# A change to a kernel

A Trainium2 kernel in raw Bass. Each change is traced through the code before it is run; then its result is given, and at the end why.

## The inputs

From the reference program:

~~~python
kernel_name = 'mk_decoder_postln_d1_seqx_r8_ef5c97'
~~~

The reference program's inputs, by name, type and shape:

~~~text
x: float32 [32, 128, 128]
ctx_1024: float32 [32, 77, 128]
L0_attn_in_proj_w: float32 [772, 128]
L0_attn_conv_w: float32 [512, 1, 4]
L0_attn_conv_b: float32 [512]
L0_attn_norm_w: float32 [256]
L0_attn_out_proj_w: float32 [128, 256]
L0_attn_dt_bias: float32 [4]
L0_attn_A_log: float32 [4]
L0_attn_D_param: float32 [4]
L0_xattn_Wq: float32 [128, 128]
L0_xattn_bq: float32 [128]
L0_xattn_Wk: float32 [128, 128]
L0_xattn_bk: float32 [128]
L0_xattn_Wv: float32 [128, 128]
L0_xattn_bv: float32 [128]
L0_ffn_keys: float32 [16, 128]
L0_ffn_w1: float32 [16, 512, 128]
L0_ffn_b1: float32 [16, 512]
L0_ffn_w2: float32 [16, 128, 512]
L0_ffn_b2: float32 [16, 128]
L0_ffn_rw: float32 [16, 128]
L0_ffn_rb: float32 [16]
~~~

## The kernel

This version passes the check below. Parts that the changes do not touch are left out, as marked.

~~~python
from contextlib import ExitStack
import numpy as np
import concourse.bass as bass
from concourse import mybir
F32 = mybir.dt.float32
F32R = mybir.dt.float32r
F16 = mybir.dt.float16
BF16 = mybir.dt.bfloat16
I32 = mybir.dt.int32
U32 = mybir.dt.uint32
ALU = mybir.AluOpType
ACT = mybir.ActivationFunctionType
AX_X = mybir.AxisListType.X
P = 128
SEQS, L, D = 32, 128, 128
TOKENS = SEQS * L
LC = 77
HEADS, HD = 4, 64
INNER = HEADS * HD
CONV = INNER + 2 * P
TAPS = 4
E, TOPK, FF = 16, 4, 512
NF = FF // P
EPS = 1e-5
GT = 4
GROUPS = SEQS // GT
# ... lines 27 to 38 stand in the diff
SKIP_DST = 1 << 20
NORM_FACT = float(1.0 / np.sqrt(np.float32(D)))
N_CONST = 21
N_WEIGHTS = 21
N_SCALED = 9
N_PLAN = 16
def decoder_layer(nc, x, xT, ctxT, in_wT, conv_w, conv_b, norm_w, out_wT, dt_bias, a_log, d_param,
                  wq, bq, wk, bk, wv, bv, keysT, w1T, b1T, w2T, b2, rwT, rb, out):
    with ExitStack() as ctx:
        def sb(name, shape, dt=F32):
            return ctx.enter_context(nc.sbuf_tensor(name, shape, dt))
        def bank(name):
            return ctx.enter_context(nc.psum_tensor(name, [P, 512], F32))
        sems = {}
        def sem(name):
            if name not in sems:
                sems[name] = ctx.enter_context(nc.semaphore(name))
            return sems[name]
        def wait(eng, name, count):
            if not (isinstance(count, int) and count <= 0):
# ... lines 59 to 61 left out
                wait(eng, name, 16 * g + 16)
            else:
                wait(eng, name, 8 * (g - p) + 16)
        rows_dram = nc.dram_tensor("rows_dram", [E * REGION + STEP, ROW_W], F32).ap()
        parts_dram = nc.dram_tensor("parts_dram", [TOPK * TOKENS, D], F32).ap()
        x2_dram = nc.dram_tensor("x2_dram", [SEQS, L, D], F32).ap()
        ident = sb("ident", [P, P])
        ident16 = sb("ident16", [P, P], F16)
        causal = sb("causal", [P, P])
        after = sb("after", [P, P], F32R)
        before16 = sb("before16", [P, P], BF16)
        ones16 = sb("ones16", [P, P], BF16)
        ones = sb("ones", [P, P])
        unscale16 = sb("unscale16", [2, P], F16)
# ... lines 76 to 82 stand in the diff
        eps4 = sb("eps4", [P, GT])
        pad_rows = sb("pad_rows", [P, HALVES, ROW_W])
        conv_hi = sb("conv_hi", [P, TAPS, CONV], F32R)
        conv_lo = sb("conv_lo", [P, TAPS, CONV], F32R)
        z_hi = sb("z_hi", [P, INNER], F32R)
        z_lo = sb("z_lo", [P, INNER], F32R)
        convb = sb("convb", [P, 4])
        convb_half = sb("convb_half", [P, 4])
        out_wn = sb("out_wn", [P, 2, D])
        normw = sb("normw", [P, 2])
        dcol = sb("dcol", [P, 2])
        d_diag = sb("d_diag", [P, 2, P])
        dtb = sb("dtb", [P, HEADS])
        alog = sb("alog", [P, HEADS])
# ... lines 97 to 116 left out
        used = {"at": 0}
        def take(*shape):
            n = int(np.prod(shape))
            v = arena[:, used["at"]:used["at"] + n]
            used["at"] += n
            assert used["at"] <= ARENA, used["at"]
            if len(shape) == 2:
                v = v.rearrange("p (a b) -> p a b", b=shape[1])
            if len(shape) == 3:
                v = v.rearrange("p (a b c) -> p a b c", b=shape[1], c=shape[2])
            return v
        in_w = take(CONV + INNER + HEADS)
        conv_wb = take(TAPS, CONV)
        conv_f = take(TAPS, CONV)
        z_half = take(INNER)
        xT_all = take(SEQS, L)
        dtw = take(8, SEQS * HEADS)
        after_f = take(P)
        before_f = take(P)
        out_w = take(2, D)
        wv_s = take(D)
        bv_s = take(D)
        b2_lo = xT_all[0:1, E:E + E // 2, :].rearrange("p e d -> p (e d)").bitcast(F16)
        b2_stage = xT_all[0:1, 0:E, :].rearrange("p e d -> p (e d)")
        used["at"] = 0
        x_tok = [take(GT, D) for _ in range(2)]
        ctx_s = [take(GT, LC + 1) for _ in range(2)]
        th = [take(GTOK) for _ in range(2)]
        xbc = take(4, GTOK)
        z_gate = take(GT, INNER)
        xdt = take(GT, INNER)
        cb_masked = take(GT, L)
        decay = [take(HEADS, L) for _ in range(2)]
        gatedT = take(GT, 2, P)
        res1 = take(GT, D)
        x1 = [take(GT, D) for _ in range(2)]
        junk = take(INNER)
        kT_s = take(GT, LC)
        used["at"] = 0
        xg = [take(HALVES, ROW_W) for _ in range(ROWS_RING)]
# ... lines 157 to 163 stand in the diff
        parts = [take(TOPK, GT * D) for _ in range(2)]
        total = [take(GT, D) for _ in range(2)]
        y_out = [take(GT, D) for _ in range(2)]
        dta = sb("dta", [P, 3, SEQS * HEADS])
        dta_g = [sb(f"dta_g{p}", [P, 3, GT * HEADS]) for p in range(2)]
        xT_g = [sb(f"xT_g{p}", [P, GT, L]) for p in range(2)]
        x_hi = [sb(f"x_hi{p}", [P, GT, PADT], F32R) for p in range(2)]
        x_lo = [sb(f"x_lo{p}", [P, GT, PADT], F32R) for p in range(2)]
        adt_hi = sb("adt_hi", [P, 2 * HEADS, L], F32R)
        adt_lo = sb("adt_lo", [P, 2 * HEADS, L], F32R)
        x1T_s = sb("x1T_s", [P, GTOK])
        qT_s = sb("qT_s", [P, GTOK])
        v_s = sb("v_s", [P, GT, D])
        prob = sb("prob", [P, GT, LC])
# ... lines 178 to 206 left out
        cnt = sb("cnt", [1, E])
        n_steps = sb("n_steps", [1, E])
        last_step = sb("last_step", [1, E])
        step_ef = sb("step_ef", [1, STEPS])
        steps_before = sb("steps_before", [1, STEPS])
        row_f = sb("row_f", [1, STEPS])
        step_row = sb("step_row", [1, STEPS], I32)
        step_e = sb("step_e", [1, STEPS], I32)
# ... lines 215 to 217 left out
        turn_ps = [banks[p][:, 0:STEP].bitcast(F16).rearrange("p (a b) -> p a b", a=2) for p in range(2)]
# ... lines 219 to 239 left out
        def group_loop(eng, parts_of, schedule=SCHEDULE):
            def iteration(g, p):
                for part, lag in schedule:
                    if part not in parts_of or isinstance(g, int) and not 0 <= g - lag < GROUPS:
# ... lines 244 to 253 left out
        def _(sp):
            for q in range(4):
                n = SEQS // 4
                sp.dma_start(xT_all[:, n * q:n * q + n, :],
                             xT[:, n * L * q:n * L * (q + 1)].rearrange("d (s l) -> d s l", l=L)
                             ).then_inc(sem("xT_loaded"), 16)
            def load_x(g, p):
                wait(sp, "x_lo", g - 1)
                sp.dma_start(xT_g[p][:, :, :], xT3[:, bass.ds(GT * g, GT), :]).then_inc(sem(f"xT_loaded{p}"), 16)
                wait(sp, "res1", GT * (g - 1))
                sp.dma_start(x_tok[p], x[bass.ds(GT * g, GT), :, :].rearrange("s l d -> l s d")
                             ).then_inc(sem(f"x_loaded{p}"), 16)
            def load_ctx(g, p):
                wait(sp, "v_proj", g - 1)
                wait(sp, "k_proj", g - 1)
                sp.dma_start(ctx_s[p][:, :, 0:LC],
                             ctxT[:, bass.ds(GT * g, GT), :]).then_inc(sem(f"ctx_loaded{p}"), 16)
            def load_w1(c, p):
                for n in range(2):
                    wait(sp, "w1_low", 2 * c + n - 1)
                    sp.dma_start(w1_stage[n][:, :], w1T[:, bass.ds(2 * c + n, 1), :].rearrange("d e f -> d (e f)")
                                 ).then_inc(sem(f"w1_loaded{n}"), 16)
            sp.wait_ge(sem("dt_proj"), 1)
            sp.dma_start(b2_stage, b2).then_inc(sem("b2_loaded"), 16)
            xT3 = xT.rearrange("d (s l) -> d s l", l=L)
            sp.wait_ge(sem("conv_low"), 1)
            sp.wait_ge(sem("z_low"), 1)
            sp.wait_ge(sem("dt_split"), 3)
            sp.wait_ge(sem("b2_low"), 1)
            sp.dma_start(b2_16[1:2, :, :].rearrange("p e d -> p (e d)"), b2_lo).then_inc(sem("b2_split"), 16)
            sp.wait_ge(sem("b2_split"), 16)
            sp.wait_ge(sem("masks"), 2)
            sp.wait_ge(sem("scaled"), N_SCALED)
            group_loop(sp, {"load_x": load_x, "load_w1": load_w1, "load_ctx": load_ctx})
            sp.wait_ge(sem("plan"), N_PLAN)
            for p in range(2):
                sp.wait_ge(sem(f"rows_sent{p}"), 16 * GT * TOPK * GROUPS // 2 + 16)
            with sp.Fori(0, E) as e:
                at = sp.value_load(pad_at[0:1, bass.ds(e, 1)], min_val=0, max_val=E * REGION - STEP)
                sp.dma_start(rows_dram[bass.ds(at, STEP), :].rearrange("(i p) w -> p i w", p=P),
                             pad_rows[:, :, :]).then_inc(sem("padded"), 16)
            sp.wait_ge(sem("padded"), 16 * E)
            def load_rows(j, b):
                at = sp.value_load(step_row[0:1, bass.ds(j, 1)], min_val=0, max_val=E * REGION)
                sp.dma_start(xg[b], rows_dram[bass.ds(at, STEP), :].rearrange("(i p) w -> p i w", p=P)
                             ).then_inc(sem(f"xg_loaded{b}"), 16)
            for b in range(ROWS_RING):
# ... lines 301 to 310 stand in the diff
            def load_parts(i):
                for p in range(2):
                    wait(sp, f"normed{p}", i)
                    sp.dma_start(x2_back[p], x2_dram[bass.ds(GT * (2 * i + p), GT), :, :].rearrange("s l d -> l s d")
                                 ).then_inc(sem(f"parts_loaded{p}"), 16)
                    for k in range(TOPK):
                        sp.dma_start(parts[p][:, k, :].rearrange("p (t d) -> p t d", d=D),
                                     parts_v[:, k, bass.ds(GT * (2 * i + p), GT), :]
                                     ).then_inc(sem(f"parts_loaded{p}"), 16)
            load_parts(0)
            with sp.Fori(1, GROUPS // 2) as i:
                load_parts(i)
            for p in range(2):
                sp.wait_ge(sem(f"stored{p}"), 16 * (GROUPS // 2))
        @block.gpsimd
        def _(pool):
# ... lines 327 to 329 left out
            pool.memset(pad_rows[:, :, :], 0.0).then_inc(sem("const0"), 1)
            pool.memset(upto[:, :, :], 1.0).then_inc(sem("const0"), 1)
            c = sem("constants")
            pool.memset(ones16[:, :], 1.0).then_inc(c, 1)
            pool.memset(unscale16[:, :], 1.0 / W_SCALE).then_inc(c, 1)
            pool.memset(minus_half[:, :], -0.5).then_inc(c, 1)
            pool.memset(eps4[:, :], EPS).then_inc(c, 1)
            pool.memset(carry16[1][:, :], 0.0).then_inc(c, 1)
            for p in range(2):
                pool.memset(x_hi[p][:, :, :].bitcast(F32), 0.0).then_inc(c, 1)
                pool.memset(x_lo[p][:, :, :].bitcast(F32), 0.0).then_inc(c, 1)
            pool.iota(iota_e[:, :], [[1, E]], base=0, channel_multiplier=0,
                      allow_small_or_imprecise_dtypes=True).then_inc(c, 1)
            pool.iota(region_of[:, :], [[REGION, E]], base=0, channel_multiplier=0,
# ... lines 344 to 350 stand in the diff
            pool.wait_ge(sem("const0"), 5)
            for m in (ident, ident16):
                pool.affine_select(out=m[:, :], in_=m[:, :], compare_op=ALU.not_equal, fill=1.0, base=0,
                                   pattern=[[-1, P]], channel_multiplier=1).then_inc(c, 1)
            pool.affine_select(out=causal[:, :], in_=ones[:, :], compare_op=ALU.is_ge, fill=0.0, base=0,
                               pattern=[[1, P]], channel_multiplier=-1).then_inc(c, 1)
            pool.affine_select(out=after_f, in_=ones[:, :], compare_op=ALU.is_gt, fill=0.0, base=0,
                               pattern=[[-1, P]], channel_multiplier=1).then_inc(c, 1)
            pool.affine_select(out=before_f, in_=ones[:, :], compare_op=ALU.is_gt, fill=0.0, base=0,
                               pattern=[[1, P]], channel_multiplier=-1).then_inc(c, 1)
            pool.affine_select(out=upto[:, :, :], in_=upto[:, :, :], compare_op=ALU.is_ge, fill=0.0, base=0,
                               pattern=[[1, E], [-1, E]], channel_multiplier=0).then_inc(c, 1)
            pool.iota(pad_rows[:, :, DST_COL:DST_COL + 1].bitcast(I32), [[0, HALVES]], base=SKIP_DST,
                      channel_multiplier=0).then_inc(c, 1)
# ... lines 365 to 371 left out
                                   ).then_inc(sem("x_lo"), 1)
            def spread_adt(g, p, h):
                wait(pool, "dta_g", g + 1)
                wait(pool, "seg", GT * g + 2 * h)
                gate()
                for n, dst in ((1, adt_hi), (2, adt_lo)):
                    col = dta_g[p][:, n, 2 * HEADS * h:2 * HEADS * (h + 1)]
                    pool.affine_select(out=dst[:, :, :], in_=col.unsqueeze(2).to_broadcast([P, 2 * HEADS, L]),
                                       compare_op=ALU.is_ge, fill=0.0, base=0,
                                       pattern=[[0, 2 * HEADS], [1, L]], channel_multiplier=-1
                                       ).then_inc(sem("adt"), 1)
            def inv_sqrt(n, src, name_in, count, name_out, done_count):
                wait(pool, name_in, count)
                pool.tensor_tensor(var_e[n][:, :], src, eps4[:, :], ALU.add).then_inc(sem(name_out + "_e"), 1)
# ... lines 386 to 393 stand in the diff
            def norm_a(g, p):
                inv_sqrt(0, mv[0][:, :, 1], "mv0", g + 1, "rstd0", g + 1)
            def norm_b(b, p):
                inv_sqrt(1, mv[1][:, :, 1], "mv1", b + 1, "rstd1", b + 1)
            def send_rows(c_, p, t):
                wait(pool, "pos", c_ + 1)
                wait(pool, "row_copies", c_ + 1)
                wait(pool, "row_w", c_ + 1)
                wait(pool, "row_dst", c_ + 1)
                gate()
                for k in range(TOPK):
                    n = TOPK * t + k
                    pool.indirect_dma_start(rows_dram, bass.IndirectOffsetOnAxis(ap=pos[p][:, n:n + 1], axis=0),
                                            rows[p][:, t, k, :], None).then_inc(sem(f"rows_sent{p}"), 16)
# ... lines 408 to 412 left out
            limit = pool.to_reg(TOPK * TOKENS - 1)
            def send_parts(j, b):
                pool.wait_ge(sem("y_scaled"), HALVES * (j + 1))
                gate()
                for i in range(HALVES):
                    dst = xg[b][:, i, DST_COL:DST_COL + 1].bitcast(U32)
                    pool.indirect_dma_start(parts_dram, bass.IndirectOffsetOnAxis(ap=dst, axis=0),
                                            y_s[b % Y_RING][:, i, :], None, bounds_check=limit, oob_is_err=False
                                            ).then_inc(sem(f"parts_sent{b % Y_RING}"), 16)
            with pool.Fori(0, STEPS // ROWS_RING) as i:
                for b in range(ROWS_RING):
                    send_parts(ROWS_RING * i + b, b)
# ... lines 425 to 429 left out
        def _(act):
# ... lines 431 to 540 left out
            def row_high(c, p):
# ... lines 542 to 545 left out
                act.dma_start(x2_dram[bass.ds(GT * c, GT), :, :].rearrange("s l d -> l s d"), x2[p][:, :, :]
                              ).then_inc(sem(f"x2_stored{p}"), 16)
            def w1_high(c, p):
                for n in range(2):
                    wait_load(act, f"w1_loaded{n}", c, None)
                    act.activation(w1_hi[:, bass.ds(2 * c + n, 1), :, :].rearrange("p e f m -> p (e f m)"),
                                   w1_stage[n][:, :], ACT.Copy, scale=W_SCALE).then_inc(sem("w1_high"), 1)
            def top_exp(c, p):
# ... lines 554 to 557 left out
                act.activation(rows[p][:, :, 1:TOPK, 0:D],
                               rows[p][:, :, 0:1, 0:D].to_broadcast([P, GT, TOPK - 1, D]), ACT.Copy
# ... lines 560 to 565 left out
            def gelus(j, p, b):
                ex = act.value_load(step_e[0:1, bass.ds(j, 1)], min_val=0, max_val=E - 1)
                wait(act, "down", j - 1)
                for f in range(NF):
                    act.wait_ge(sem("up"), 2 * j + f // 2 + 1)
                    hb = banks[2 + 2 * p + f // 2]
                    act.activation(hid[p][:, f, :], hb[:, (f % 2) * STEP:(f % 2 + 1) * STEP], ACT.Gelu,
                                   bias=b1_s[:, bass.ds(ex, 1), f:f + 1].rearrange("p e f -> p (e f)"),
# ... lines 574 to 577 left out
            with act.Fori(1, STEPS // 2) as i:
                for p in range(2):
                    gelus(2 * i + p, p, 0)
            with act.Fori(0, GROUPS // 2) as i:
                for p in range(2):
                    act.wait_ge(sem(f"normed{p}"), i + 1)
                    act.dma_start(out[bass.ds(GT * (2 * i + p), GT), :, :].rearrange("s l d -> l s d"), y_out[p]
                                  ).then_inc(sem(f"stored{p}"), 16)
        @block.vector
        def _(dve):
# ... lines 588 to 593 left out
            v.tensor_tensor(dt3[:, 0, :, :], dtv, dtb[:, :].unsqueeze(1).to_broadcast([P, SEQS, HEADS]), ALU.add
# ... lines 595 to 600 left out
            v.scalar_tensor_tensor(conv_f, conv_wb, 0.5, in_w[:, INNER:INNER + CONV].unsqueeze(1).to_broadcast(
                [P, TAPS, CONV]), ALU.mult, ALU.mult).then_inc(sem("conv_full"), 1)
            dve.wait_ge(sem("dt_exp"), 1)
            v.tensor_scalar(dtw[:, 3, :], dtw[:, 2, :], 1.0, None, ALU.add).then_inc(sem("dt_onep"), 1)
            v.tensor_scalar(z_half, in_w[:, 0:INNER], 0.5, None, ALU.mult).then_inc(sem("z_full"), 1)
            dve.wait_ge(sem("dt_onep"), 1)
            v.tensor_scalar(dtw[:, 5, :], dtw[:, 3, :], -1.0, None, ALU.add).then_inc(sem("dt_log"), 1)
# ... lines 608 to 619 left out
            v.tensor_tensor(dtw[:, 7, :], dtw[:, 5, :], dtw[:, 6, :], ALU.add).then_inc(sem("dt_log"), 1)
            dve.wait_ge(sem("dt_log"), 7)
            v.scalar_tensor_tensor(dta[:, 0, :], dtw[:, 0, :], 0.0, dtw[:, 7, :], ALU.max, ALU.add
# ... lines 623 to 625 left out
            v.scalar_tensor_tensor(dt3[:, 1, :, :], dta[:, 0, :].rearrange("p (s h) -> p s h", h=HEADS), -1.0,
                                   a_exp[:, :].unsqueeze(1).to_broadcast([P, SEQS, HEADS]), ALU.mult, ALU.mult
# ... lines 628 to 645 left out
            v.scalar_tensor_tensor(route_w[:, :], keys_s[:, :], 2.0, rw_s[:, :], ALU.mult, ALU.add).then_inc(s, 1)
# ... lines 647 to 655 left out
            def group_dt(g, p):
                wait(dve, "adt", 4 * (g - 1))
                v.tensor_copy(dta_g[p][:, :, :], dta[:, :, bass.ds(GT * HEADS * g, GT * HEADS)]
                              ).then_inc(sem("dta_g"), 1)
            def silu(c):
                def run(g, p):
                    wait(dve, "conv_tanh", 4 * g + c + 1)
                    v.scalar_tensor_tensor(xbc[:, c, :], th[c % 2], 1.0, xbc[:, c, :], ALU.add, ALU.mult
                                           ).then_inc(sem("xbc"), 1)
                return run
            def z_gates(h):
                def run(g, p):
                    wait(dve, "z_tanh", 2 * g + h + 1)
                    zz = z_gate[:, 2 * h:2 * h + 2, :].rearrange("p t n -> p (t n)")
                    v.scalar_tensor_tensor(zz, zz, 1.0, front[h][:, :], ALU.add, ALU.mult
                                           ).then_inc(sem("z_gate"), 1)
                return run
            def times_dt(g, p):
                wait(dve, "dta_g", g + 1)
                wait(dve, "y", GT * g)
                for h in range(2):
                    wait(dve, "x_turned", 2 * g + h + 1)
                    dtc = dta_g[p][:, 0, 2 * HEADS * h:2 * HEADS * (h + 1)]
                    v.tensor_tensor(xdt[:, 2 * h:2 * h + 2, :].rearrange("p t (h n) -> p (t h) n", n=HD),
                                    front[h][:, :].rearrange("p (a n) -> p a n", n=HD),
                                    dtc.unsqueeze(2).to_broadcast([P, 2 * HEADS, HD]), ALU.mult
                                    ).then_inc(sem("xdt"), 1)
            def mask_cb(g, p):
                wait(dve, "cb", g + 1)
                v.tensor_tensor(cb_masked, mids[0][:, :].rearrange("p (t l) -> p t l", t=GT),
                                causal[:, :].unsqueeze(1).to_broadcast([P, GT, L]), ALU.mult
                                ).then_inc(sem("cb_masked"), 1)
            def mix(t):
                def run(g, p):
                    wait(dve, "cb_masked", g + 1)
                    wait(dve, "decay", GT * g + t + 1)
                    v.tensor_tensor(decay[t % 2], decay[t % 2],
                                    cb_masked[:, t:t + 1, :].to_broadcast([P, HEADS, L]), ALU.mult
# ... lines 694 to 719 left out
            def residual1(g, p):
# ... lines 721 to 723 left out
                for t in range(GT):
                    v.scalar_tensor_tensor(res1[:, t, :], mids[1][:, t * D:(t + 1) * D], rstd[2][:, t:t + 1],
                                           x_tok[p][:, t, :], ALU.mult, ALU.add).then_inc(sem("res1"), 1)
# ... lines 727 to 731 left out
            def v_out(b, p):
                wait(dve, "v_proj", b + 1)
                wait(dve, "attended", b)
                v.tensor_tensor(v_s[0:LC, :, :], late[0][0:LC, :].rearrange("p (t d) -> p t d", t=GT),
                                bv_n[0:LC, :].unsqueeze(1).to_broadcast([LC, GT, D]), ALU.add
                                ).then_inc(sem("v"), 1)
            def row_max(b, p):
                wait(dve, "scores", b + 1)
                wait(dve, "prob", GT * b)
                v.tensor_reduce(neg_max[:, :], late[0][:, 0:GT * LC].rearrange("p (t l) -> p t l", t=GT),
                                AX_X, ALU.max, negate=True).then_inc(sem("neg_max"), 1)
            def residual2(b, p):
# ... lines 744 to 749 left out
                for t in range(GT):
                    v.scalar_tensor_tensor(res2[:, t, :], late[0][:, t * D:(t + 1) * D], prob_rsum[:, t:t + 1],
                                           x1[p][:, t, :], ALU.mult, ALU.add).then_inc(sem("res2"), 1)
                moments(1, b, res2, "res2")
            def norm1(b, p):
                if not isinstance(b, int) or b >= 2:
# ... lines 756 to 760 left out
            def w1_low(c, p):
                for n in range(2):
                    wait(dve, "w1_high", 2 * c + n + 1)
                    hi = w1_hi[:, bass.ds(2 * c + n, 1), :, :].rearrange("p e f m -> p (e f m)")
                    lo = w1_lo[:, bass.ds(2 * c + n, 1), :, :].rearrange("p e f m -> p (e f m)")
                    v.scalar_tensor_tensor(lo, w1_stage[n][:, :], W_SCALE, hi, ALU.mult, ALU.subtract
                                           ).then_inc(sem("w1_low"), 1)
            def top_experts(c, p):
                wait(dve, "logits", c + 1)
                v.tensor_tensor(logit[:, :, :], late[1][:, 0:GT * E].rearrange("p (t e) -> p t e", t=GT),
                                route_b[:, :].unsqueeze(1).to_broadcast([P, GT, E]), ALU.add
# ... lines 772 to 786 left out
                v.tensor_tensor(d4[:, :, :], top8[:, :, 0:TOPK], top8[:, :, 0:1].to_broadcast([P, GT, TOPK]),
                                ALU.subtract).then_inc(sem("top_diff"), 1)
            def chosen(c, p):
# ... lines 790 to 792 left out
                v.tensor_scalar(rows[p][:, :, :, DST_COL].bitcast(U32),
                                dst_of[p][:, :].rearrange("p (t k) -> p t k", k=TOPK), 0.0, None, ALU.add
                                ).then_inc(sem("row_dst"), 1)
                v.tensor_scalar(dst_of[1 - p][:, :], dst_of[p][:, :], float(GTOK), None, ALU.add
                                ).then_inc(sem("dst_next"), 1)
                wait(dve, "idx_f", c + 1)
                v.tensor_tensor(onehot[:, :, :],
                                idx_f[:, :, :].rearrange("p t k -> p (t k)").unsqueeze(2).to_broadcast(
                                    [P, GT * TOPK, E]),
                                iota_e[:, :].unsqueeze(1).to_broadcast([P, GT * TOPK, E]), ALU.is_equal
# ... lines 803 to 805 left out
                with nc.allow_low_precision(reason="zeros and ones"):
                    v.tensor_reduce(picked[:, :, :], onehot[:, :, :].rearrange("p (t k) e -> p t e k", t=GT),
                                    AX_X, ALU.add).then_inc(sem("picked"), 1)
            def weights(c, p):
                wait(dve, "top_exp", c + 1)
                v.tensor_reduce(s4[:, :], e4[:, :, :], AX_X, ALU.add).then_inc(sem("top_sum"), 1)
                wait(dve, "picked", c + 1)
                v.tensor_reduce(group_n[:, :], picked[:, :, :].rearrange("p t e -> p e t"), AX_X, ALU.add
# ... lines 814 to 817 left out
                v.tensor_tensor(carry16[p][:, :], carry16[1 - p][:, :], group_n[:, :], ALU.add
                                ).then_inc(sem("carry"), 1)
                wait(dve, "top_recip", c + 1)
                v.tensor_tensor(rows[p][:, :, :, W_COL], e4[:, :, :],
                                r4[:, :].unsqueeze(2).to_broadcast([P, GT, TOPK]), ALU.mult
                                ).then_inc(sem("row_w"), 1)
            def slots(c, p):
                wait(dve, "ranks", c + 1)
                v.tensor_tensor(slot[:, :, :], late[1][:, 0:GT * E].rearrange("p (t e) -> p t e", t=GT),
                                region_of[:, :].unsqueeze(1).to_broadcast([P, GT, E]), ALU.add
                                ).then_inc(sem("slot"), 1)
                wait(dve, "slot", c + 1)
                v.tensor_tensor(onehot[:, :, :].rearrange("p (t k) e -> p t k e", t=GT),
                                onehot[:, :, :].rearrange("p (t k) e -> p t k e", t=GT),
                                slot[:, :, :].unsqueeze(2).to_broadcast([P, GT, TOPK, E]), ALU.mult
                                ).then_inc(sem("chosen"), 1)
                wait(dve, "chosen", c + 1)
                v.tensor_reduce(pos_f[:, :], onehot[:, :, :], AX_X, ALU.add).then_inc(sem("pos_f"), 1)
                wait(dve, "pos_f", c + 1)
                v.tensor_copy(pos[p][:, :], pos_f[:, :]).then_inc(sem("pos"), 1)
            group_loop(dve, {"dt": group_dt, "xdt": times_dt, "cb_masked": mask_cb, "res1": residual1,
                             "norm0": norm0, "v_out": v_out, "neg_max": row_max, "res2": residual2,
                             "norm1": norm1, "w1_low": w1_low, "top": top_experts, "chosen": chosen,
                             "weight": weights, "slots": slots}
                       | {f"xbc{c}": silu(c) for c in range(4)} | {f"z_gate{h}": z_gates(h) for h in range(2)}
                       | {f"mix{t}": mix(t) for t in range(GT)} | {f"gate{h}": gates(h) for h in range(2)})
            plan, n_plan = sem("plan"), [0]
            def planned(ins):
                ins.then_inc(plan, 1)
                n_plan[0] += 1
                dve.wait_ge(plan, n_plan[0])
            dve.wait_ge(sem("counts"), 1)
# ... lines 850 to 861 stand in the diff
            planned(v.tensor_tensor(done[:, :, :], done[:, :, :],
                                    n_steps[:, :].unsqueeze(1).to_broadcast([1, STEPS, E]), ALU.mult))
            planned(v.tensor_reduce(steps_before[:, :], done[:, :, :], AX_X, ALU.add))
            planned(v.tensor_tensor(row_f[:, :], step_no[:, :], steps_before[:, :], ALU.subtract))
            planned(v.tensor_scalar(row_f[:, :], row_f[:, :], float(STEP), None, ALU.mult))
            planned(v.scalar_tensor_tensor(row_f[:, :], step_ef[:, :], float(REGION), row_f[:, :],
                                           ALU.mult, ALU.add))
            planned(v.tensor_scalar(step_row[:, :], row_f[:, :], float(E * REGION), None, ALU.min))
            planned(v.tensor_scalar(step_e[:, :], step_ef[:, :], float(E - 1), None, ALU.min))
            assert n_plan[0] == N_PLAN
            def turned(j, p):
                dve.wait_ge(sem("rows_turned"), j + 1)
                wait(dve, "up", 2 * (j - 1))
                v.tensor_copy(xgT[p], turn_ps[p]).then_inc(sem("xgT"), 1)
# ... lines 876 to 882 stand in the diff
                                    xg[b][:, i, W_COL:W_COL + 1], None, ALU.mult).then_inc(sem("y_scaled"), 1)
            def step(j, b):
                turned(j, b % 2)
                if not isinstance(j, int) or j >= 2:
                    scaled(j - 2, b % 2, (b - 2) % ROWS_RING)
            for j in range(ROWS_RING):
                step(j, j)
            with dve.Fori(1, STEPS // ROWS_RING) as i:
                for b in range(ROWS_RING):
                    step(ROWS_RING * i + b, b)
            for j in (STEPS - 2, STEPS - 1):
                scaled(j, j % 2, j % ROWS_RING)
            def last(i):
                for p in range(2):
# ... lines 897 to 899 left out
                    v.tensor_tensor(tot, x2_back[p].rearrange("p t d -> p (t d)"), parts[p][:, 0, :], ALU.add
                                    ).then_inc(sem("sum"), 1)
                    for k in range(1, TOPK):
                        dve.wait_ge(sem("sum"), TOPK * f + k)
                        v.tensor_tensor(tot, tot, parts[p][:, k, :], ALU.add).then_inc(sem("sum"), 1)
# ... lines 905 to 924 left out
        def _(pe):
# ... lines 926 to 943 left out
            def conv(c):
                def run(g, p):
# ... lines 946 to 953 left out
                    w = slice(c * P, (c + 1) * P)
# ... lines 955 to 968 left out
            def turn_x(g, p):
                wait(pe, "xbc", 4 * g + 2)
                for h in range(2):
                    wait(pe, "z_gate", 2 * g + h + 1)
                    for t in (2 * h, 2 * h + 1):
                        for c in range(2):
                            at = (t % 2) * INNER + c * P
                            ins = nc.tensor.transpose(front[h][:, at:at + P], xbc[:, c, t * L:(t + 1) * L],
                                                      ident[:, :])
                    ins.then_inc(sem("x_turned"), 1)
            def segments(t):
                def run(g, p):
                    wait(pe, "adt", 4 * g + 2 * (t // 2) + 2)
                    wait(pe, "decay", GT * g + t - 1)
                    hs = slice(HEADS * (t % 2), HEADS * (t % 2 + 1))
# ... lines 984 to 987 left out
            def pair_products(g, p):
                wait(pe, "xbc", 4 * g + 4)
                wait(pe, "gatedT", 2 * g)
                for t in range(GT):
                    ts = slice(t * L, (t + 1) * L)
                    ins = mm(mids[0][:, ts], xbc[:, 2, ts], xbc[:, 3, ts], start=True, stop=True)
                ins.then_inc(sem("cb"), 1)
            def outputs(t):
                def run(g, p):
# ... lines 997 to 1003 left out
                    for c in range(2):
                        at = (t % 2) * INNER + c * P
                        mm(ps[:, at:at + P], xbc[:, c, t * L:(t + 1) * L], d_diag[:, c, :], start=True, stop=False)
                        for h in (2 * c, 2 * c + 1):
                            at = (t % 2) * INNER + h * HD
                            ins = mm(ps[:, at:at + HD], decay[t % 2][:, h, :], xdt[:, t, h * HD:(h + 1) * HD],
# ... lines 1010 to 1012 left out
            def gate_T(g, p):
                for h in range(2):
                    wait(pe, "gated", 2 * g + h + 1)
                    for t in (2 * h, 2 * h + 1):
                        for c in range(2):
                            at = (t % 2) * INNER + c * P
                            ins = nc.tensor.transpose(mids[1 - h][:, at:at + P], z_gate[:, t, c * P:(c + 1) * P],
# ... lines 1020 to 1078 left out
            def ranks(c, p):
                wait(pe, "picked", c + 1)
                wait(pe, "carry", c)
                if not isinstance(c, int) or c + 1 < GROUPS:
# ... lines 1083 to 1086 left out
                for t in range(GT - 1):
                    n = GT - 1 - t
                    mm(ps[:, (t + 1) * E:GT * E].rearrange("p (t e) -> p t e", e=E), ones16[:, :],
                       picked[:, t:t + 1, :].to_broadcast([P, n, E]), start=False, stop=False)
                mm(ps[:, 0:GT * E].rearrange("p (t e) -> p t e", e=E), ones16[:, :],
                   carry16[1 - p][:, :].unsqueeze(1).to_broadcast([P, GT, E]), start=False, stop=True
# ... lines 1093 to 1100 left out
            pe.wait_ge(sem("xdt"), 2 * GROUPS)
            mm(banks[0][:, 0:E], ones16[:, :], carry16[(GROUPS - 1) % 2][:, :], start=True, stop=True
               ).then_inc(sem("counts"), 1)
            pe.wait_ge(sem("plan"), N_PLAN)
            pe.wait_ge(sem("w1_low"), E)
            pe.wait_ge(sem("w2_loaded"), 64)
            pe.wait_ge(sem("b2_split"), 16)
            pe.wait_ge(sem("x2"), GROUPS)
            def turn(j, p, b):
                pe.wait_ge(sem(f"xg_loaded{b}"), 16 // ROWS_RING * (j - b) + 16)
                wait(pe, "xgT", j - 1)
                for hl in range(2):
                    for i in range(HALVES):
                        ins = nc.tensor.transpose(turn_ps[p][:, hl, i * P:(i + 1) * P],
# ... lines 1115 to 1122 stand in the diff
                    ps = banks[2 + 2 * p + f // 2][:, (f % 2) * STEP:(f % 2 + 1) * STEP]
                    wh = w1_hi[:, bass.ds(ex, 1), f, :].rearrange("p e m -> p (e m)")
                    wl = w1_lo[:, bass.ds(ex, 1), f, :].rearrange("p e m -> p (e m)")
# ... lines 1126 to 1133 stand in the diff
                    for f in range(NF):
                        if i == 0:
                            pe.wait_ge(sem("hidden"), NF * j + f + 1)
                        ins = mm(ps, hid[p][:, f, i * P:(i + 1) * P],
                                 w2_s[:, bass.ds(ex, 1), f, :].rearrange("p e m -> p (e m)"),
                                 start=(f == 0), stop=False)
                    ins = mm(ps, unscale16[:, :], b2_16[:, bass.ds(ex, 1), :].rearrange("p e m -> p (e m)"),
# ... lines 1141 to 1159 stand in the diff
           L0_attn_dt_bias, L0_attn_A_log, L0_attn_D_param, L0_xattn_Wq, L0_xattn_bq, L0_xattn_Wk, L0_xattn_bk,
           L0_xattn_Wv, L0_xattn_bv, L0_ffn_keys, L0_ffn_w1, L0_ffn_b1, L0_ffn_w2, L0_ffn_b2, L0_ffn_rw,
           L0_ffn_rb):
    import concourse.bacc as _bacc
    from concourse.bass_utils import run_bass_kernel_spmd as _run
    a = [np.asarray(v) for v in (
        x, ctx_1024, L0_attn_in_proj_w, L0_attn_conv_w, L0_attn_conv_b, L0_attn_norm_w, L0_attn_out_proj_w,
        L0_attn_dt_bias, L0_attn_A_log, L0_attn_D_param, L0_xattn_Wq, L0_xattn_bq, L0_xattn_Wk, L0_xattn_bk,
        L0_xattn_Wv, L0_xattn_bv, L0_ffn_keys, L0_ffn_w1, L0_ffn_b1, L0_ffn_w2, L0_ffn_b2, L0_ffn_rw, L0_ffn_rb)]
    (xx, cc, inw, cw, cb, nw, ow, dtb, al, dp, wq, bq, wk, bk, wv, bv, keys, w1, b1, w2, b2, rw, rb) = a
    laid = dict(
        x=xx, xT=xx.reshape(TOKENS, D).T, ctxT=cc.transpose(2, 0, 1), in_wT=inw.T,
        conv_w=cw.reshape(CONV, TAPS).T.reshape(-1), conv_b=cb.reshape(4, P).T, norm_w=nw.reshape(2, P).T,
        out_wT=ow.T.reshape(2, P, D).transpose(1, 0, 2), dt_bias=dtb, a_log=al, d_param=dp,
# ... lines 1174 to 1186 left out
~~~

## The check

Each version is built for the chip and then run in the instruction-level simulator with its race detector on. The run must end, and the outputs must be finite and agree with the reference within bounds. A version can fail by a data race, a semaphore race, a deadlock, NaN or inf, wrong values, a read of memory that it has not written, or a refusal by the build. The simulator fills memory that was never written with NaN and refuses most reads of bytes that still belong to an earlier tile. The race detector takes semaphore waits and drains, with what follows from them, as order. Queue order serves between TensorE's matmuls and transposes, except in the row-tile case below; on another engine it does not order a compute instruction's write after an earlier compute instruction's read, whatever the distance. It also counts as data races, when nothing orders them, two engines on one PSUM bank and 32-partition quadrant, reads included; two matmuls from different row tiles of one tiling mode into one bank and quadrant; and two Pool instructions in which different Q7 cores both read or both write the same 16 partitions, the cores being counted from each operand's start partition. A wait on an engine's compute instruction covers its earlier compute instructions. Most reads of SBUF or PSUM bytes last written under another tensor's name are refused, padding included.

## Change 1, to the kernel above

~~~diff
--- before.py
+++ after.py
@@ -27,12 +27,13 @@
 GTOK = GT * L
 PADT = 132
 OFF = TAPS - 1
-STEP = 256
+STEP = 128
 HALVES = STEP // P
 STEPS = -(-(TOPK * TOKENS + E * (STEP - 1)) // STEP)
 ROWS_RING, Y_RING = 8, 4
 STEPS += -STEPS % ROWS_RING
 REGION = TOKENS + STEP
+MULTIPLES = TOKENS // STEP
 ROW_W = 130
 W_COL, DST_COL = 128, 129
 W_SCALE = 64.0
@@ -76,7 +77,7 @@
         iota_e = sb("iota_e", [P, E])
         region_of = sb("region_of", [P, E])
         dst_of = [sb(f"dst_of{n}", [P, GT * TOPK]) for n in range(2)]
-        multiples = sb("multiples", [1, E])
+        multiples = sb("multiples", [1, MULTIPLES])
         step_no = sb("step_no", [1, STEPS])
         upto = sb("upto", [1, E, E])
         minus_half = sb("minus_half", [P, GT])
@@ -157,7 +158,8 @@
         xgT = [take(STEP).bitcast(F16).rearrange("p (a b) -> p a b", a=2) for _ in range(2)]
         hid = [take(NF, STEP) for _ in range(2)]
         y_s = [take(HALVES, D) for _ in range(Y_RING)]
-        over = take(E, E)[0:1, :, :]
+        over = take(E, MULTIPLES)[0:1, :, :]
+        before_e = take(E, E)[0:1, :, :]
         done = take(STEPS, E)[0:1, :, :]
         used["at"] = 0
         x2_back = [take(GT, D) for _ in range(2)]
@@ -301,10 +303,10 @@
                 load_rows(b, b)
             with sp.Fori(1, STEPS // ROWS_RING) as i:
                 for b in range(ROWS_RING):
-                    sp.wait_ge(sem(f"parts_sent{b % Y_RING}"), 32 * (ROWS_RING // Y_RING * (i - 1) + b // Y_RING + 1))
+                    sp.wait_ge(sem(f"parts_sent{b % Y_RING}"), 16 * HALVES * (ROWS_RING // Y_RING * (i - 1) + b // Y_RING + 1))
                     load_rows(ROWS_RING * i + b, b)
             for q in range(Y_RING):
-                sp.wait_ge(sem(f"parts_sent{q}"), 32 * (STEPS // Y_RING))
+                sp.wait_ge(sem(f"parts_sent{q}"), 16 * HALVES * (STEPS // Y_RING))
             for p in range(2):
                 sp.wait_ge(sem(f"x2_stored{p}"), 16 * (GROUPS // 2))
             parts_v = parts_dram.rearrange("(k n p) d -> p k n d", k=TOPK, p=P)
@@ -344,7 +346,7 @@
                       allow_small_or_imprecise_dtypes=True).then_inc(c, 1)
             pool.iota(dst_of[0][:, :], [[L, GT], [TOKENS, TOPK]], base=0, channel_multiplier=1,
                       allow_small_or_imprecise_dtypes=True).then_inc(c, 1)
-            pool.iota(multiples[:, :], [[STEP, E]], base=0, channel_multiplier=0,
+            pool.iota(multiples[:, :], [[STEP, MULTIPLES]], base=0, channel_multiplier=0,
                       allow_small_or_imprecise_dtypes=True).then_inc(c, 1)
             pool.iota(step_no[:, :], [[1, STEPS]], base=0, channel_multiplier=0,
                       allow_small_or_imprecise_dtypes=True).then_inc(c, 1)
@@ -386,8 +388,9 @@
                 wait(pool, name_out + "_e", done_count)
                 pool.tensor_tensor(rstd[n][:, :], var_e[n][:, :], minus_half[:, :], ALU.pow).then_inc(sem(name_out), 1)
             pool.wait_ge(c, N_CONST)
-            for p in range(HALVES):
-                pool.dma_start(rows_dram[E * REGION + p * P:E * REGION + (p + 1) * P, :], pad_rows[:, p, :]
+            for p in range(2):
+                at = slice(p * STEP // 2, (p + 1) * STEP // 2)
+                pool.dma_start(rows_dram[E * REGION + at.start:E * REGION + at.stop, :], pad_rows[at, 0, :]
                                ).then_inc(sem(f"rows_sent{p}"), 16)
             def norm_y(g, p):
                 inv_sqrt(2, ss[:, :], "sumsq", GT * (g + 1), "rms", g + 1)
@@ -850,12 +853,12 @@
             planned(v.tensor_copy(cnt[:, :], banks[0][0:1, 0:E]))
             planned(v.tensor_tensor(pad_f[:, :], cnt[:, :], region_of[0:1, :], ALU.add))
             planned(v.tensor_copy(pad_at[:, :], pad_f[:, :]))
-            planned(v.tensor_tensor(over[:, :, :], cnt[:, :].unsqueeze(2).to_broadcast([1, E, E]),
-                                    multiples[:, :].unsqueeze(1).to_broadcast([1, E, E]), ALU.is_gt))
+            planned(v.tensor_tensor(over[:, :, :], cnt[:, :].unsqueeze(2).to_broadcast([1, E, MULTIPLES]),
+                                    multiples[:, :].unsqueeze(1).to_broadcast([1, E, MULTIPLES]), ALU.is_gt))
             planned(v.tensor_reduce(n_steps[:, :], over[:, :, :], AX_X, ALU.add))
-            planned(v.tensor_tensor(over[:, :, :], n_steps[:, :].unsqueeze(1).to_broadcast([1, E, E]),
+            planned(v.tensor_tensor(before_e[:, :, :], n_steps[:, :].unsqueeze(1).to_broadcast([1, E, E]),
                                     upto[:, :, :], ALU.mult))
-            planned(v.tensor_reduce(last_step[:, :], over[:, :, :], AX_X, ALU.add))
+            planned(v.tensor_reduce(last_step[:, :], before_e[:, :, :], AX_X, ALU.add))
             planned(v.tensor_tensor(done[:, :, :], last_step[:, :].unsqueeze(1).to_broadcast([1, STEPS, E]),
                                     step_no[:, :].unsqueeze(2).to_broadcast([1, STEPS, E]), ALU.is_le))
             planned(v.tensor_reduce(step_ef[:, :], done[:, :, :], AX_X, ALU.add))
@@ -876,7 +879,7 @@
             def scaled(j, p, b):
                 if not isinstance(j, int) or j >= Y_RING:
                     q = b % Y_RING
-                    dve.wait_ge(sem(f"parts_sent{q}"), 32 // Y_RING * (j - q))
+                    dve.wait_ge(sem(f"parts_sent{q}"), 16 * HALVES // Y_RING * (j - q))
                 for i in range(HALVES):
                     dve.wait_ge(sem("down"), j + 1)
                     v.tensor_scalar(y_s[b % Y_RING][:, i, :], banks[6 + p][:, i * D:(i + 1) * D],
@@ -1115,8 +1118,9 @@
                                                   xg[b][:, i, hl * D // 2:(hl + 1) * D // 2].bitcast(F16),
                                                   ident16[:, :])
                 ins.then_inc(sem("rows_turned"), 1)
-            def up(j, p):
-                ex = pe.value_load(step_e[0:1, bass.ds(j, 1)], min_val=0, max_val=E - 1)
+            def expert_of(j):
+                return pe.value_load(step_e[0:1, bass.ds(j, 1)], min_val=0, max_val=E - 1)
+            def up(j, p, ex):
                 wait(pe, "xgT", j + 1)
                 for f in range(NF):
                     wait(pe, "hidden", NF * (j - 2) + 2 * (f // 2) + 2)
@@ -1126,8 +1130,7 @@
                     ins = three(ps, wh, wl, xgT[p][:, 0, :], xgT[p][:, 1, :])
                     if f % 2:
                         ins.then_inc(sem("up"), 1)
-            def down(j, p):
-                ex = pe.value_load(step_e[0:1, bass.ds(j, 1)], min_val=0, max_val=E - 1)
+            def down(j, p, ex):
                 wait(pe, "y_scaled", HALVES * (j - 1))
                 for i in range(HALVES):
                     ps = banks[6 + p][:, i * D:(i + 1) * D]
@@ -1141,19 +1144,24 @@
                              start=False, stop=True)
                 ins.then_inc(sem("down"), 1)
             def step(j, b):
+                looped = not isinstance(j, int)
+                if looped or j >= 1:
+                    up_e = expert_of(j - 1)
+                if looped or j >= 2:
+                    down_e = expert_of(j - 2)
                 turn(j, b % 2, b)
-                if not isinstance(j, int) or j >= 1:
-                    up(j - 1, (b - 1) % 2)
-                if not isinstance(j, int) or j >= 2:
-                    down(j - 2, b % 2)
+                if looped or j >= 1:
+                    up(j - 1, (b - 1) % 2, up_e)
+                if looped or j >= 2:
+                    down(j - 2, b % 2, down_e)
             for j in range(ROWS_RING):
                 step(j, j)
             with pe.Fori(1, STEPS // ROWS_RING) as i:
                 for b in range(ROWS_RING):
                     step(ROWS_RING * i + b, b)
-            up(STEPS - 1, (STEPS - 1) % 2)
-            down(STEPS - 2, (STEPS - 2) % 2)
-            down(STEPS - 1, (STEPS - 1) % 2)
+            up(STEPS - 1, (STEPS - 1) % 2, expert_of(STEPS - 1))
+            for j in (STEPS - 2, STEPS - 1):
+                down(j, j % 2, expert_of(j))
 _INS = ["x", "xT", "ctxT", "in_wT", "conv_w", "conv_b", "norm_w", "out_wT", "dt_bias", "a_log", "d_param",
         "wq", "bq", "wk", "bk", "wv", "bv", "keysT", "w1T", "b1T", "w2T", "b2", "rwT", "rb"]
 def kernel(x, ctx_1024, L0_attn_in_proj_w, L0_attn_conv_w, L0_attn_conv_b, L0_attn_norm_w, L0_attn_out_proj_w,
~~~

### Trace

1. Hunks in order.
 - Constants: `STEP` 256→128, so `HALVES` 2→1; `STEPS`, `REGION` follow; new `MULTIPLES`.
 - `multiples` becomes [1, MULTIPLES].
 - Arena: `over` is [E, MULTIPLES], new `before_e`; xg, xgT, hid, y_s shrink, `done` grows.
 - SP: two `parts_sent` waits use `16 * HALVES`.
 - Pool: iota width; the two pad DMAs send half a tile of partitions each, on `rows_sent0/1`.
 - DVE plan: new shapes, second product goes to `before_e`.
 - DVE `scaled`: new wait factor.
 - PE: `expert_of` hoisted ahead of `turn`; `up`, `down` take the register.

2. Numbers. (4·4096 + 16·127)/128 = 18416/128, rounded up 144, already a multiple of 8. `REGION` = 4224, `MULTIPLES` = 32, `E * REGION` = 67584. The DRAM tensor has 67584+128 rows. An expert can receive at most 4096 rows, since a token names an expert once. Multiples 0..3968 give up to 32 steps, so `cnt > multiple` counts ceil(cnt/128). The worst total of steps fits 144.

3. Pad bounds: could a pad run into the next region? The last expert full gives 15·4224+4096 = 67456, and `max_val=E * REGION - STEP` is 67456. For each e, cnt+128 ≤ 4224. Closed. Idle steps: `step_ef` = 16 gives a row of at least 67584, and `ALU.min` makes it 67584; its 128 rows end exactly at the tensor's end. All values are exact in fp32.

4. Sentinel DMAs. p=0 sends `pad_rows[0:64, 0, :]` to rows 67584..67647; p=1 sends 64:128 to 67648..67711. Shapes are [64,130] both sides. Is the source written? The memset counts in `const0` (waited to 5 before the iota), and the iota on `DST_COL` counts in c, waited by `pool.wait_ge(c, N_CONST)`. The number of c increments is unchanged. A loop over `HALVES` would now have left `rows_sent1` without its 16, but the loop is `range(2)`, so SP's `16 * GT * TOPK * GROUPS // 2 + 16` is met by both.

5. Arena in fp32 words. xg 0–1040, xgT –1296, hid –2320, y_s –2832, over –3344, before_e –3600, done –5904. The old layout ended at 7200, so the assertion is safe. The named tensors grow: six step arrays by 256 bytes, `multiples` by 64, `pad_rows` shrinks by 520, about 1 KiB net. The full total cannot be formed from the printed lines.

6. New overlaps with the group phase: x_tok 0–1024, ctx_s –1648, th –2672, xbc –4720, z_gate –5744, xdt –6768. Does the plan's write of `over` and `done` on DVE race with reads of xbc, z_gate or xdt? PE's reads are earlier than the `counts` matmul, and DVE waits `counts`; a wait covers PE's earlier instructions. DVE's own reads of xbc precede `xbc` increments that PE waits for, hence come before `counts`; z_gate goes through `gated` to PE likewise. Closed.
 hid now lies on ctx_s and th. ScalarE writes it after `up`, and PE passed `pe.wait_ge(sem("plan"), N_PLAN)` first; the plan's DVE instructions follow the silu reads of th. xg lies on x_tok and 16 words of ctx_s: SP waits `plan`, which covers DVE's residual read and, through `counts`, PE. Ordered.

7. The final phase: x2_back 0–1024, parts –5120, total –6144, y_out –7168. parts covers the last 16 words of xg, xgT, hid, y_s, over, before_e and part of done. SP waits every `parts_sent`, which follows `y_scaled` and so `down`; hid reads are done. done was last read in the plan. total and y_out are DVE writes after all of the plan's waits. Closed.

8. Plan chain: each `planned` is followed by a wait on its count, so `before_e` is complete before its reduce, and the number of calls is still 16. Written shapes [1,16,32], [1,16,16] and [1,144,16] match their broadcasts.

9. `parts_sent` by hand. One DMA per step, 16 each. `scaled` j=4, q=0: 16//4·4 = 16, so step 0 was sent. j=8: 32, steps 0 and 4. j=143, q=3: 4·140 = 560 = 35 sends, the 35 earlier ones; correct for 36 in all. SP i=1, b=0: 16, step 0; b=4: 32, step 4; i=17, b=7: 16·(32+1+1) = 544, 34 sends, through step 135, whose buffer is xg[7]. Final 16·36 = 576. Can two sends on one semaphore mix? Send j+4 needs `y_scaled` from `scaled(j+4)`, which first waits for send j in full. The Trainium skill's page "DMA: Bandwidth & Descriptors" warns of shared semaphores with several DMAs in flight; here one is in flight per q.

10. PE counts. `turn` waits `2*(j-b)+16`: j=8, b=0 gives 32. `down(j)` waits `y_scaled` j-1, meaning `scaled(j-2)` on the same bank is done. `send_parts` waits j+1. All agree with one increment per step. `if i == 0` still covers the only i, so hid is always waited for.

11. PSUM. turn_ps is 128 words viewed [P,2,128] fp16; each transpose reads 64 words as 128 fp16 and fills 128 slots at unit step from a 4-byte boundary, which the Trainium skill's "PSUM — Partial Sum Buffer" gives as the form landing in place. Reuse of bank p waits `xgT` j-1, i.e. DVE's read at j-2. Up banks use two 128-column halves; gelu waits after odd f, and PE waits `hidden` for both halves of j-2. Down uses columns 0–127. The counts read from bank 0 precedes `plan`, which PE waits for.

12. `expert_of` reads `step_e` after the `plan` wait. At j=1 `up_e` is step 0's, `down_e` absent; at j=8, steps 7 and 6. In the tail, up 143, down 142, 143. The number of loads per body is unchanged; two registers live at once. Does hoisting alter waiting? It touches no semaphore, so no cycle arises. The loops have 144/8 = 18 and 144/2 = 72 trips without remainder.

13. Size-1 dimensions: iota pattern [[0,1]] over [P,1,1], and `"(i p) w -> p i w"` with i=1, are consistent. Unprinted lines (gelu tail, `ARENA`) cannot be judged.

14. Weighing: no fault found. The riskiest new access is `done` and `over` on xbc and z_gate bytes, closed by `dve.wait_ge(sem("counts"), 1)`. The forecast is a pass, with small residual doubt on unprinted lines and space.

Verdict before the run: it passes the check (chance of passing: 86 in 100).

### Result

The version passed the check.

## Why change 1 passed

A near version deadlocked:

~~~text
DeadlockException: Deadlock detected!
simulate(): machine quiescent with 19 timeline(s) still parked — deadlock:
  Core 0: ACT waits for PL, PL waits for PE, PE waits for ACT.
  The program has branches, so an instruction said to be still to come may never run.
  Core 0: ACT is stuck at I-1592 (Activation, kernel.py:544): rows_sent1 (Sem125) is 0 and must be >= 16. PL I-808 (DMACopy, kernel.py:406) would add 16, but comes 6 instructions after I-798, where PL is stuck; 47 more instructions would add to it.
  Core 0: P
~~~

From that version to this one (the hunks that bear on the fault; 11 others are left out):

~~~diff
--- before.py
+++ after.py
@@ -387,6 +389,7 @@
                 pool.tensor_tensor(rstd[n][:, :], var_e[n][:, :], minus_half[:, :], ALU.pow).then_inc(sem(name_out), 1)
             pool.wait_ge(c, N_CONST)
-            for p in range(HALVES):
-                pool.dma_start(rows_dram[E * REGION + p * P:E * REGION + (p + 1) * P, :], pad_rows[:, p, :]
+            for p in range(2):
+                at = slice(p * STEP // 2, (p + 1) * STEP // 2)
+                pool.dma_start(rows_dram[E * REGION + at.start:E * REGION + at.stop, :], pad_rows[at, 0, :]
                                ).then_inc(sem(f"rows_sent{p}"), 16)
             def norm_y(g, p):
~~~

The place most easily broken is the pair of sentinel DMAs on Pool. They do two jobs: they fill the idle-step rows from `E * REGION`, and each gives its `rows_sent{p}` a first 16. SP's wait `16 * GT * TOPK * GROUPS // 2 + 16` counts that first 16 for both p.

In the near version the loop was `for p in range(HALVES)`. With `STEP` at 128, `HALVES` is 1, so only `rows_sent0` got its 16. The message shows ACT at an Activation with `rows_sent1` at 0, needing 16, and the next increment on Pool a DMACopy six instructions behind the one where Pool is stuck; Pool waits for PE and PE for ACT. That later DMACopy is likely an indirect send of `send_rows`, whose rows ACT must first fill, so the wait closes a cycle.

Here `for p in range(2)` with `at = slice(p * STEP // 2, (p + 1) * STEP // 2)` sends 64 rows each: 67584 to 67647 and 67648 to 67711. Both semaphores get 16 and all 128 sentinel rows are written. The rule comes from the code: a wait's starting credit must be given for every parity. The other 11 hunks between the two versions are not printed, so whether the near version held further faults cannot be told here; its run stopped at this one.

On a chip. No chip run of this version is shown, and a pass in the simulator leaves that open.

The trace in hindsight. The forecast was right. Step 4 decided it: it saw that a loop over `HALVES` would have left `rows_sent1` without its 16, and found `range(2)`. It tied this to SP's wait after the group loop, while the near run stopped earlier, at ACT's first wait on `rows_sent1`, which stands in lines left out. Recounted and correct: 144 steps, 67584, 67456, the arena ends 1040 to 5904, waits 16, 32, 560, 544 and 576. One count in step 12 is wrong: the printed loops over `STEPS // ROWS_RING` on SP, DVE and PE start at 1 and have 17 trips, only Pool's has 18, and ACT's `act.Fori(1, STEPS // 2)` has 71, not 72. The point it serves, that 144 divides by 8 and by 2, holds. The pass settles the space doubt of steps 5 and 13 for the build, and the unprinted lines for this check. The lines that step 13 left open, and the writer of `y_out` in step 7, are not printed.

To carry over. When a tile constant is halved, check every loop over a count derived from it that also feeds semaphores indexed by parity: each semaphore must still get the starting increment that its waits include.
